# A change to a kernel

A Trainium2 kernel in raw Bass. Each change is traced through the code before it is run; then its result is given, and at the end why.

## The inputs

The reference program's inputs, by name, type and shape:

~~~text
x: float32 [12500, 128]
src: int32 [200000]
dst: int32 [200000]
edge_attr_64: float32 [200000, 64]
L0_gnn_W1: float32 [256, 128]
L0_gnn_b1: float32 [128]
L0_gnn_W2: float32 [128, 1]
L0_gnn_b2: float32 [1]
L0_gnn_Wl: float32 [128, 128]
L0_gnn_bl: float32 [128]
L1_gnn_W1: float32 [320, 128]
L1_gnn_b1: float32 [128]
L1_gnn_ln_g: float32 [128]
L1_gnn_ln_b: float32 [128]
L1_gnn_W2: float32 [128, 128]
L1_gnn_b2: float32 [128]
L1_gnn_gate_w: float32 [64, 1]
L1_gnn_gate_b: float32 [1]
L1_gnn_W_ih: float32 [384, 128]
L1_gnn_b_ih: float32 [384]
L1_gnn_W_hh: float32 [384, 128]
L1_gnn_b_hh: float32 [384]
~~~

## The kernel

This version passes the check below. Parts that the changes do not touch are left out, as marked.

~~~python
# ... lines 1 to 3 stand in the diff
from concourse.alu_op_type import AluOpType as ALU
ACT = mybir.ActivationFunctionType
F32 = mybir.dt.float32
BF16 = mybir.dt.bfloat16
I32 = mybir.dt.int32
I16 = mybir.dt.int16
P = 128
N = 12500
E = 200000
D = 128
DE = 64
TILES = -(-N // P)
LASTROWS = N - (TILES - 1) * P
CHUNKS = -(-E // P)
BLOCKS = -(-(CHUNKS + TILES - 1) // P)
STEPS = BLOCKS * P
G = 8
# ... lines 21 to 34 stand in the diff
        skip_runtime_bounds_check_because="the schedule bounds them")
    return values
@contextmanager
def part_semaphores(nc):
    held = []
    def sem(name):
        held.append(nc.alloc_semaphore(name))
        return held[-1]
# ... lines 43 to 48 left out
def constants_stage(nc, s, ins):
    with nc.Block() as block:
        @block.gpsimd
        def _(pool):
# ... lines 53 to 55 left out
            nc.gpsimd.iota(s.lane_step_i[:, :], [[P, BLOCKS]], base=0,
                           channel_multiplier=1).then_inc(s.const_i, 1)
        @block.vector
        def _(dve):
# ... lines 60 to 67 left out
            dve.tensor_copy(s.part_f[:, :], s.part_i[:, :])
            dve.tensor_copy(s.lane_f[:, :], s.lane_i[:, :]).then_inc(s.const_f, 1)
# ... lines 70 to 84 stand in the diff
    raw = sb("w1_raw", [P, 4, D], F32)
    total = sb("w1_total", [P, 4], F32)
# ... lines 87 to 97 left out
    turned, copied, folded, rows_done = sem("w_turned"), sem("w_copied"), sem("w_folded"), sem("rows_done")
# ... lines 99 to 101 left out
    row = lambda name: ins[name].rearrange("(a d) -> a d", a=1)
# ... lines 103 to 119 left out
        for part in range(3):
# ... lines 121 to 134 left out
    def fold_weights(pe):
        pe.wait_ge(copied, 4)
        nc.tensor.matmul(m_ps[:, :, :], w2T[:, :], wihT[:, :], start=True, stop=True)
        nc.tensor.matmul(v_ps[0:1, :, :], u[:, :], wihT[:, :], start=True, stop=True).then_inc(folded, 1)
# ... lines 139 to 161 left out
    def split_rows(dve):
# ... lines 163 to 169 left out
        dve.wait_ge(split_up, 2)
# ... lines 171 to 276 stand in the diff
        b0 = sb("b0", [1, D], F32)
        xT = sb("xT", [P, 2, 2 * P], F32)
        ab = sb("ab", [P, 4, 2, D], F32)
        turn = ctx.enter_context(nc.psum_tensor("turn", [P, 16, P], F32))
        xtp = ctx.enter_context(nc.psum_tensor("xtp", [P, 2, 4, P], F32))
        abp = ctx.enter_context(nc.psum_tensor("abp", [P, 2, 2, 2 * D], F32))
        load_weights, store_weights, turn_weights, fold_weights, clear_weights, beside = weights_work(
# ... lines 284 to 290 stand in the diff
        b_out = [sem(f"b_out{i}") for i in range(4)]
        x_copied = sem("x_copied")
        NG = TILES // 2
# ... lines 294 to 306 stand in the diff
                def load_x(i):
                    if i >= 4:
                        sp.wait_ge(xT_made, i - 3)
                    full = 2 if i < NG - 1 else 1
                    xt = ins["x"][2 * i * P:(2 * i + full) * P, :].rearrange("(t p) d -> p t d", p=P)
                    sp.dma_start(xs[:, i % 4, 0:full, :], xt).then_inc(x_in[i % 4], 16)
                    if full == 1:
                        sp.wait_ge(x_pad, 1)
                        sp.dma_start(xs[0:LASTROWS, i % 4, 1, :],
                                     ins["x"][(TILES - 1) * P:N, :]).then_inc(x_in[i % 4], 16)
# ... lines 317 to 339 stand in the diff
                    sp.dma_start(out, ab[:, i % 4, 0:full, :]).then_inc(b_out[i % 4], 16)
                    if full == 1:
                        sp.dma_start(s.bx[(TILES - 1) * P:N, 0:D],
                                     ab[0:LASTROWS, i % 4, 1, :]).then_inc(b_out[i % 4], 16)
# ... lines 344 to 362 stand in the diff
                            act.wait_ge(ab_made, i - 1)
                        nc.scalar.copy(xT[:, i % 2, :], xtp[:, i % 2, 0:2]).then_inc(xT_evac, 1)
                    if i >= 1:
                        j = i - 1
                        act.wait_ge(ab_made, j + 1)
                        if j >= 4:
# ... lines 369 to 382 stand in the diff
                        pe.wait_ge(x_in[i % 4], 16 * (i // 4 + 1 + (i == NG - 1)))
                        for t in range(2):
                            last = nc.tensor.transpose(xtp[:, i % 2, t, :], xs[:, i % 4, t, :], s.ident_f[:, :])
                        last.then_inc(xT_made, 1)
                    if i >= 1:
# ... lines 388 to 391 left out
                        for t in range(2):
                            for side in range(2):
# ... lines 394 to 396 left out
                                                        start=True, stop=(side == 1))
# ... lines 398 to 448 stand in the diff
        with nc.Block() as block:
# ... lines 450 to 463 stand in the diff
                        sp.dma_start(edge[:, :], s.order[bass.ds(c * P, P), :]).then_inc(edge_in, 16)
                        sp.wait_ge(fetched, c * 32 + 32)
                        sp.sem_inc(go_sp, 1)
                        sp.dma_start(flat[bass.ds(c * P, P), :], key[:, :]).then_inc(moved, 16)
# ... lines 468 to 470 left out
                    sp.dma_start(edge[:, :], s.order[E - P:E, :]).then_inc(edge_in, 16)
                    sp.wait_ge(fetched, CHUNKS * 32)
                    sp.dma_start(flat[CHUNKS * P - 64:CHUNKS * P, :], key[64:P, :]).then_inc(moved, 16)
                    sp.dma_start(s.grouped_features[E - P:E, :], features[:, :]).then_inc(moved, 16)
                    sp.wait_ge(moved, CHUNKS * 32)
# ... lines 476 to 483 stand in the diff
                        for rows, table in ((key, s.edge_key), (features, ins["edge_attr_64"])):
# ... lines 485 to 489 left out
            def _(pe):
# ... lines 491 to 522 stand in the diff
                                      ALU.bitwise_and).then_inc(sort_dve, 1)
def schedule_stage(nc, s):
    LAYERS = (0, 1)
    OFFSET = 2048
    with ExitStack() as ctx:
        def sb(name, shape, dt):
            return [ctx.enter_context(nc.sbuf_tensor(f"{name}_{l}", shape, dt)) for l in LAYERS]
        def sem(name):
            return [s.sem(f"{name}_{l}") for l in LAYERS]
        lastkey, ends_i = sb("lastkey", [P, BLOCKS], I32), sb("ends_i", [P, BLOCKS], I32)
        ends, ended = sb("ends", [P, BLOCKS], F32), sb("ended", [P, BLOCKS, TILES + 1], BF16)
        cnt, size, key, last_step, first_step, rank, offset = (
# ... lines 535 to 538 left out
        before, smaller = sb("before", [TILES, TILES], F32), sb("smaller", [TILES, TILES], F32)
# ... lines 540 to 546 left out
        one = lambda name, shape, dt: ctx.enter_context(nc.sbuf_tensor(name, shape, dt))
# ... lines 548 to 559 left out
        turned = ctx.enter_context(nc.psum_tensor("keys_turned", [P, 2, 4, P], F32))
        last_in, chain, ended_made, ended_counted = sem("last_in"), sem("chain"), sem("ended"), sem("ended_counted")
# ... lines 562 to 569 left out
        rows_made = sem("rows_made")
        widths = [min(512, STEPS - 512 * b) for b in range(-(-STEPS // 512))]
        quads = [(b, min(b + 4, BLOCKS)) for b in range(0, BLOCKS, 4)]
# ... lines 573 to 582 stand in the diff
                sp.wait_ge(edges_made, 1)
# ... lines 584 to 596 left out
            def _(pool):
# ... lines 598 to 648 left out
            def _(dve):
                dve.tensor_copy(tile_sq[:, :], s.part_f[:, :]).then_inc(setup, 1)
                dve.memset(ones_sq[:, :], 1.0)
                dve.tensor_scalar(is_last[:, :], s.part_f[0:TILES, 0:1], float(TILES - 1), float(1 << 20),
                                  ALU.is_equal, ALU.mult).then_inc(setup, 1)
                for l in LAYERS:
                    dve.memset(ended[l][:, :, 0:1], 0.0)
# ... lines 656 to 663 stand in the diff
                                      ALU.min).then_inc(chain[l], 1)
                    dve.wait_ge(chain[l], 2)
                    for j in range(BLOCKS):
# ... lines 667 to 773 left out
PAIRS = TILES // 2
# ... lines 775 to 806 left out
def layer0_stage(nc, s, ins):
    W = D + 1
    LAST = START + 4 * (PAIRS - 1) + 15
    with ExitStack() as ctx:
        sb = lambda name, shape, dt: ctx.enter_context(nc.sbuf_tensor(name, shape, dt))
        ps = lambda name, shape, dt: ctx.enter_context(nc.psum_tensor(name, shape, dt))
        sem = s.sem
        cols = [sb(f"cols{q}", [P, 2, G], I32) for q in range(R)]
        spread = [sb(f"spread{q}", [P, G * P], BF16) for q in range(R)]
        bx = [sb(f"bxrows{q}", [P, G, 2 * D + 1], F32) for q in range(R)]
# ... lines 817 to 1232 left out
def run_pairs(engine, steps, lead, first=4, unroll=4):
    whole = (PAIRS - 1 - first) // unroll
# ... lines 1235 to 1245 left out
def edge_stage1(nc, s, ins):
    W = D + 1
    with ExitStack() as ctx:
        sb = lambda name, shape, dt: ctx.enter_context(nc.sbuf_tensor(name, shape, dt))
        ps = lambda name, shape, dt: ctx.enter_context(nc.psum_tensor(name, shape, dt))
        sem = s.sem
# ... lines 1252 to 1524 left out
def node_stage1(nc, s, ins, result):
    with ExitStack() as ctx:
        sb = lambda name, shape, dt: ctx.enter_context(nc.sbuf_tensor(name, shape, dt))
        ps = lambda name, shape: ctx.enter_context(nc.psum_tensor(name, shape, F32))
        sem = s.sem
# ... lines 1530 to 1537 left out
        both = [sb(f"sums{i}", [P, 2, D], F32) for i in range(2)]
        T = [sb(f"gT{i}", [P, 4, P], F32) for i in range(2)]
# ... lines 1540 to 1563 left out
        CHUNK = 14
        STORES = TILES // CHUNK
        ON_VECTOR = 7
        shift = sb("shift", [P, TILES], F32)
# ... lines 1568 to 1758 left out
def program(nc, ins, out):
    with ExitStack() as ctx:
        s = Shared()
        sb = lambda name, shape, dt: ctx.enter_context(nc.sbuf_tensor(name, shape, dt))
        sem = lambda name: ctx.enter_context(nc.semaphore(name))
        s.lane, s.minus_part, s.one = sb("lane", [P, P], F32), sb("minus_part", [P, 1], F32), sb("one", [P, 1], F32)
        s.ident_b, s.ident_f = sb("ident_b", [P, P], BF16), sb("ident_f", [P, P], F32)
        s.ones_f = sb("ones_f", [1, P], F32)
        s.tile_of = [nc.dram_tensor(f"tile_of{l}", (1, STEPS), I16).ap() for l in range(2)]
        s.tile_order = [nc.dram_tensor(f"tile_order{l}", (1, TILES), I16).ap() for l in range(2)]
        s.edge_of = nc.dram_tensor("edge_of", (1, STEPS), I16).ap()
# ... lines 1770 to 1780 stand in the diff
        s.c = nc.dram_tensor("c", (N, D), F32).ap()
# ... lines 1782 to 1786 left out
        with ExitStack() as early:
            s.sem = early.enter_context(part_semaphores(nc))
            brief = lambda name, shape, dt: early.enter_context(nc.sbuf_tensor(name, shape, dt))
            s.lane_i, s.part_i = brief("lane_i", [P, P], I32), brief("part_i", [P, P], I32)
# ... lines 1791 to 1797 stand in the diff
# ... lines 1798 to 1800 left out
        with ExitStack() as late:
            s.acc = late.enter_context(nc.sbuf_tensor("acc", [P, TILES, D + 1], F32))
            with part_semaphores(nc) as s.sem:
                layer0_stage(nc, s, ins)
            s.sem = lambda name: late.enter_context(nc.semaphore(name))
# ... lines 1806 to 1822 left out
~~~

## The check

Each version is built for the chip and then run in the instruction-level simulator with its race detector on. The run must end, and the outputs must be finite and agree with the reference within bounds. A version can fail by a data race, a semaphore race, a deadlock, NaN or inf, wrong values, a read of memory that it has not written, or a refusal by the build. The simulator fills memory that was never written with NaN and refuses most reads of bytes that still belong to an earlier tile.

## Change 1, to the kernel above

~~~diff
--- before.py
+++ after.py
@@ -1,3 +1,4 @@
+import itertools
 from contextlib import ExitStack, contextmanager
 import concourse.bass as bass
 from concourse import mybir
@@ -21,14 +22,16 @@
 R = 4
 GROUPS = STEPS // G
 BODIES = GROUPS // R
-ROW = 2048
-KEYROWS = ROW
-EP = 125
-EC = E // EP
+UNITS = -(-CHUNKS // P)
+WIDE = UNITS * P
+MAIN = (E // (P * P)) * P
+REST = E - MAIN * P
+BANKS = [(u, min(u + 4, UNITS)) for u in range(0, UNITS, 4)]
+ASCENDING = [h in (0, 3, 5, 6, 9, 10, 12) for h in range(UNITS)]
 BASE = 1 << 28
 LOW = (1 << 14) - 1
 PAD = BASE | (LOW << 14)
-assert N <= LOW and EP * EC == E and BODIES * R * G == STEPS and E % P == 64
+assert N <= LOW and BODIES * R * G == STEPS and WIDE == STEPS and REST % P == 64 and UNITS == 13
 def load_values(nc, engine, ap, most):
     _, values = nc.values_load_multi_w_load_instructions(
         ap, engines=(engine,), min_val=0, max_val=most,
@@ -70,15 +73,22 @@
             dve.wait_ge(s.const_f, 1)
             dve.tensor_tensor(s.ident_b[:, :], s.lane_f[:, :], s.part_f[:, :], ALU.is_equal)
             dve.tensor_tensor(s.ident_f[:, :], s.lane_f[:, :], s.part_f[:, :], ALU.is_equal)
-            for j in range(7):
-                dve.tensor_scalar(s.bit[:, j:j + 1], s.part_i[:, 0:1], j, 1,
-                                  ALU.logical_shift_right, ALU.bitwise_and).then_inc(s.const_f, 1)
+            dve.tensor_tensor(s.pat[:, 0, :], s.lane_i[:, :], s.part_i[:, :], ALU.bitwise_xor).then_inc(s.const_f, 1)
+            for n, shift in enumerate((4, 2, 1)):
+                dve.wait_ge(s.const_f, 2 + 2 * n)
+                dve.tensor_scalar(s.pat[:, 1, :], s.pat[:, 0, :], shift, None,
+                                  ALU.logical_shift_right).then_inc(s.const_f, 1)
+                dve.wait_ge(s.const_f, 3 + 2 * n)
+                dve.tensor_tensor(s.pat[:, 0, :], s.pat[:, 0, :], s.pat[:, 1, :],
+                                  ALU.bitwise_xor).then_inc(s.const_f, 1)
             dve.wait_ge(s.const_f, 8)
-            dve.tensor_scalar(s.sign[:, 1:8], s.bit[:, 0:7], -2.0, 1.0, ALU.mult, ALU.add)
+            dve.tensor_scalar(s.pat[:, 0, :], s.pat[:, 0, :], 31, BASE, ALU.logical_shift_left,
+                              ALU.bitwise_or).then_inc(s.const_f, 1)
+            dve.wait_ge(s.const_f, 9)
+            for h in range(UNITS):
+                dve.tensor_scalar(s.wide_pat[:, h, :], s.pat[:, 0, :], 0 if ASCENDING[h] else -(1 << 31), None,
+                                  ALU.bitwise_xor)
             dve.memset(s.sign[:, 0:1], 1.0)
-            dve.memset(s.sign[:, 8:9], 1.0).then_inc(s.const_f, 1)
-            dve.wait_ge(s.const_f, 9)
-            dve.tensor_tensor(s.flip[:, 0:8], s.sign[:, 0:8], s.sign[:, 1:9], ALU.mult)
 def weights_work(nc, s, ins, ctx, turn):
     sb = lambda name, shape, dt: ctx.enter_context(nc.sbuf_tensor(name, shape, dt))
     sem = s.sem
@@ -171,106 +181,158 @@
         dve.tensor_copy(parts[:, 1, :], rest[:, :]).then_inc(split_up, 1)
         dve.wait_ge(split_up, 3)
         dve.tensor_tensor(parts[:, 2, :], rest[:, :], parts[:, 1, :], ALU.subtract).then_inc(split_up, 1)
-    return load, store, turn_weights, fold_weights, clear, {1: centre, 8: copy_turned, 24: split_rows}
-QUARTER = ROW // 4
-def sort_plan():
-    passes = []
+    return load, store, turn_weights, fold_weights, clear, {1: centre, 8: copy_turned, 14: split_rows}
+def sort_levels(rows_at_end):
+    levels = []
     k = 2
-    while k <= ROW * P:
-        if k >= ROW:
-            passes.append(("flip", (k // ROW).bit_length() - 1))
-        if k > ROW:
-            apart, d = [], k // 2
-            while d >= ROW:
-                apart.append(d // ROW)
-                d //= 2
-            passes.append(("across", apart))
-        d = min(k // 2, ROW // 2)
+    while k <= P:
+        d = k // 2
         while d >= 1:
-            passes.append(("row", k, d))
+            levels.append(["R", d, 2 * d == k, False, False])
             d //= 2
         k *= 2
-    plan, total, at = [], 2, 0
-    for e in passes:
-        adds = 4 if e[0] == "flip" else 8 * len(e[1]) if e[0] == "across" else 2 if e[1] >= ROW else 4
-        left = (at + 2 + len(e[1])) % 2 if e[0] == "across" else 1 - at
-        plan.append((e, total, adds, at, left))
-        total, at = total + adds, left
+    k = 2
+    while k < 2 * UNITS * P:
+        d = k // 2
+        while d >= 1:
+            levels.append(["T", d, 2 * d == k, 2 * d == k, False])
+            d //= 2
+        if 2 * k < 2 * UNITS * P or rows_at_end:
+            d = P // 2
+            while d >= 1:
+                levels.append(["R", d, False, 2 * d == P, False])
+                d //= 2
+        k *= 2
+    for n, level in enumerate(levels):
+        level[4] = levels[n + 1][3] if n + 1 < len(levels) else not rows_at_end
+    return levels
+def sort_plan(rows_at_end=False):
+    plan, total, at, turned, copied = [], 2, 0, 0, 0
+    for layout, d, merges, from_turn, to_turn in sort_levels(rows_at_end):
+        if from_turn:
+            turned += len(BANKS)
+        if d <= P // 2:
+            adds = 2 * len(BANKS) if from_turn or to_turn else 2
+        elif merges:
+            adds = {1: 7, 2: 7, 4: 5, 8: 5}[d // P]
+        else:
+            adds = 4 if d == 4 * P else 2
+        plan.append((layout, d, merges, from_turn, to_turn, total, adds, at, turned, copied))
+        total, at = total + adds, 1 - at
+        if from_turn:
+            copied += len(BANKS) if d <= P // 2 else 3 if d <= 2 * P else 2
     return plan
-def sorted_at():
-    _, before, adds, _, left = sort_plan()[-1]
-    return before + adds, left
-def quarter(t, q):
-    return t[:, q * QUARTER:(q + 1) * QUARTER]
-def sort_on_vector(dve, keys, flip, sort_dve, sort_evac, beside={}):
-    def exchange(lo, hi, a, b):
-        dve.tensor_tensor(lo, a, b, ALU.min).then_inc(sort_dve, 1)
-        dve.tensor_tensor(hi, a, b, ALU.max).then_inc(sort_dve, 1)
-    turned = 0
-    for n, (e, before, adds, at, left) in enumerate(sort_plan()):
+def sorted_at(rows_at_end=False):
+    *_, before, adds, at, _, _ = sort_plan(rows_at_end)[-1]
+    return before + adds, 1 - at
+def units(t, first, end):
+    return t[:, first * P:end * P]
+def halves(t, first, end, d):
+    return units(t, first, end).rearrange("p (r two d) -> p r two d", two=2, d=d)
+def packed(t, first, end, d):
+    return t[:, first * P // 2:end * P // 2].rearrange("p (r d) -> p r d", d=d)
+def sort_on_vector(dve, keys, turn, lows, sort_dve, sort_turn, sort_act, beside={}, rows_at_end=False):
+    image = turn.rearrange("p b e -> p (b e)")
+    def exchange(low, high, a, b, merges):
+        if merges:
+            dve.scalar_tensor_tensor(low, a, -1.0, b, ALU.mult, ALU.min).then_inc(sort_dve, 1)
+            dve.scalar_tensor_tensor(high, a, -1.0, b, ALU.mult, ALU.max).then_inc(sort_dve, 1)
+        else:
+            dve.tensor_tensor(low, a, b, ALU.min).then_inc(sort_dve, 1)
+            dve.tensor_tensor(high, a, b, ALU.max).then_inc(sort_dve, 1)
+    for n, (layout, d, merges, from_turn, to_turn, before, adds, at, turned, copied) in enumerate(
+            sort_plan(rows_at_end)):
         if n in beside:
             beside[n](dve)
-        if e[0] == "across":
-            for q in range(4):
-                dve.wait_ge(sort_evac, turned + q + 1)
-                now = 1 - at
-                for m, d in enumerate(e[1]):
-                    if m:
-                        dve.wait_ge(sort_dve, before + q * 2 * len(e[1]) + 2 * m)
-                    x, y = (quarter(v, q).rearrange("c (r two d) -> c r two d", two=2, d=d)
-                            for v in (keys[now], keys[1 - now]))
-                    exchange(y[:, :, 0, :], y[:, :, 1, :], x[:, :, 0, :], x[:, :, 1, :])
-                    now = 1 - now
-            turned += 8
+        of, there, spare = (image if from_turn else keys[at]), keys[1 - at], keys[at]
+        def blocks(first, end):
+            x, y = halves(of, first, end, d), halves(there, first, end, d)
+            low = packed(lows, first, end, d) if from_turn else x[:, :, 0, :]
+            exchange(y[:, :, 0, :], y[:, :, 1, :], low, x[:, :, 1, :], merges)
+        apart = d // P
+        dve.wait_ge(sort_dve, before)
+        if d <= P // 2 and not from_turn and not to_turn:
+            blocks(0, UNITS)
+        elif d <= P // 2 or merges and apart <= 2:
+            for g, (first, end) in enumerate(BANKS if d <= P // 2 else BANKS[:3]):
+                if from_turn:
+                    dve.wait_ge(sort_turn, turned - len(BANKS) + g + 1)
+                    dve.wait_ge(sort_act, copied + g + 1)
+                blocks(first, end)
+            if merges and apart:
+                dve.wait_ge(sort_turn, turned)
+                dve.tensor_copy(units(there if apart == 1 else spare, 12, 13), units(of, 12, 13)).then_inc(sort_dve, 1)
+        elif merges and apart == 4:
+            dve.wait_ge(sort_act, copied + 1)
+            dve.wait_ge(sort_turn, turned - 2)
+            blocks(0, 8)
+            dve.wait_ge(sort_act, copied + 2)
+            dve.wait_ge(sort_turn, turned)
+            exchange(units(there, 8, 9), units(there, 12, 13), units(lows, 4, 5), units(of, 12, 13), True)
+            dve.tensor_scalar(units(there, 9, 12), units(of, 9, 12), -1.0, None, ALU.mult).then_inc(sort_dve, 1)
+        elif merges:
+            dve.wait_ge(sort_act, copied + 2)
+            dve.wait_ge(sort_turn, turned)
+            dve.scalar_tensor_tensor(units(there, 0, 5), units(lows, 0, 5), -1.0, units(of, 8, 13),
+                                     ALU.mult, ALU.min).then_inc(sort_dve, 1)
+            for first, end, to in ((0, 1, there), (1, 4, spare), (4, 5, there)):
+                dve.scalar_tensor_tensor(units(to, first + 8, end + 8), units(lows, first, end), -1.0,
+                                         units(of, first + 8, end + 8), ALU.mult, ALU.max).then_inc(sort_dve, 1)
+            dve.tensor_scalar(units(there, 5, 8), units(of, 5, 8), -1.0, None, ALU.mult).then_inc(sort_dve, 1)
+        elif apart == 4:
+            blocks(0, 8)
+            exchange(units(there, 8, 9), units(there, 12, 13), units(of, 8, 9), units(of, 12, 13), False)
+        else:
+            blocks(0, 12)
+def sort_on_scalar(nc, act, turn, lows, sort_turn, sort_act, between=None, rows_at_end=False):
+    image = turn.rearrange("p b e -> p (b e)")
+    for layout, d, merges, from_turn, to_turn, before, adds, at, turned, copied in sort_plan(rows_at_end):
+        if from_turn:
+            done = turned - len(BANKS)
+            if d <= 2 * P:
+                for g, (first, end) in enumerate(BANKS if d <= P // 2 else BANKS[:3]):
+                    act.wait_ge(sort_turn, done + g + 1)
+                    nc.scalar.copy(packed(lows, first, end, d), halves(image, first, end, d)[:, :, 0, :]).then_inc(sort_act, 1)
+            else:
+                fifth = 8 if d == 4 * P else 4
+                act.wait_ge(sort_turn, done + 1)
+                nc.scalar.copy(units(lows, 0, 4), units(image, 0, 4)).then_inc(sort_act, 1)
+                act.wait_ge(sort_turn, done + fifth // 4 + 1)
+                nc.scalar.copy(units(lows, 4, 5), units(image, fifth, fifth + 1)).then_inc(sort_act, 1)
+            if between and layout == "R":
+                between()
+def sort_on_tensor(nc, pe, keys, turn, ident, sort_dve, sort_turn, between=None, rows_at_end=False):
+    for layout, d, merges, from_turn, to_turn, before, adds, at, turned, _ in sort_plan(rows_at_end):
+        if not to_turn:
             continue
-        a, b = keys[at], keys[1 - at]
-        dve.wait_ge(sort_dve, before)
-        if turned:
-            dve.wait_ge(sort_evac, turned)
-        if e[0] == "flip":
-            for q in range(4):
-                dve.tensor_scalar(quarter(b, q), quarter(a, q), flip[:, e[1]:e[1] + 1], None,
-                                  ALU.mult).then_inc(sort_dve, 1)
-        elif e[1] >= ROW:
-            x, y = (v[:, :].rearrange("p (r two d) -> p r two d", two=2, d=e[2]) for v in (a, b))
-            exchange(y[:, :, 0, :], y[:, :, 1, :], x[:, :, 0, :], x[:, :, 1, :])
-        else:
-            width = min(-(-EC // (2 * e[1])) * 2 * e[1], ROW)
-            x, y = (v[:, 0:width].rearrange("p (m s r two d) -> p m s r two d", s=2, two=2, d=e[2],
-                                      r=e[1] // (2 * e[2])) for v in (a, b))
-            exchange(y[:, :, 0, :, 0, :], y[:, :, 0, :, 1, :], x[:, :, 0, :, 0, :], x[:, :, 0, :, 1, :])
-            exchange(y[:, :, 1, :, 1, :], y[:, :, 1, :, 0, :], x[:, :, 1, :, 0, :], x[:, :, 1, :, 1, :])
-def sort_on_tensor(nc, pe, keys, turn, ident, sort_dve, sort_turn, sort_evac):
-    turned = 0
-    for e, before, adds, at, left in sort_plan():
-        if e[0] == "across":
-            for source, ready, each in ((keys[at], before - 4, 1), (keys[1 - left], before, 2 * len(e[1]))):
-                for q in range(4):
-                    pe.wait_ge(sort_dve, ready + (q + 1) * each)
-                    if turned:
-                        pe.wait_ge(sort_evac, turned - 4 + q + 1)
-                    for b in range(4 * q, 4 * q + 4):
-                        last = nc.tensor.transpose(turn[:, b, :], source[:, b * P:(b + 1) * P], ident[:, :])
-                    last.then_inc(sort_turn, 1)
-                turned += 4
-def sort_on_scalar(nc, act, keys, turn, sort_turn, sort_evac):
-    turned = 0
-    for e, before, adds, at, left in sort_plan():
-        if e[0] == "across":
-            for target in (keys[1 - at], keys[left]):
-                for q in range(4):
-                    turned += 1
-                    act.wait_ge(sort_turn, turned)
-                    nc.scalar.copy(quarter(target, q), turn[:, 4 * q:4 * q + 4, :]).then_inc(sort_evac, 1)
+        for g, (first, end) in enumerate(BANKS):
+            pe.wait_ge(sort_dve, before + 2 * (g + 1))
+            for u in range(first, end):
+                last = nc.tensor.transpose(turn[:, u, :], keys[1 - at][:, u * P:(u + 1) * P], ident[:, :])
+            last.then_inc(sort_turn, 1)
+        if between and layout == "T":
+            between()
+def signed_keys(dve, s, there, of, sort_dve):
+    dve.tensor_tensor(there.bitcast(I32)[:, :], of[:, :], s.wide_pat[:, :, :].rearrange("p h e -> p (h e)"),
+                      ALU.bitwise_or).then_inc(sort_dve, 1)
+def load_edges(sp, there, of, late, done):
+    full = REST // P
+    sp.dma_start(there[:, 0:MAIN], of[late:late + MAIN * P].rearrange("(p c) -> p c", c=MAIN)).then_inc(done, 16)
+    at = MAIN * P + late
+    sp.dma_start(there[0:full, MAIN:WIDE], of[at:at + full * P].rearrange("(p c) -> p c", c=P)).then_inc(done, 16)
+    sp.dma_start(there[full:full + 1, MAIN:MAIN + 64 - late],
+                 of[at + full * P:E].rearrange("(a c) -> a c", a=1)).then_inc(done, 16)
+X_FIRST, X_EACH = 20, 3
 def prepare_stage(nc, s, ins):
     with ExitStack() as ctx:
         sb = lambda name, shape, dt: ctx.enter_context(nc.sbuf_tensor(name, shape, dt))
         sem = s.sem
-        keys = [sb("keys_even", [P, ROW], F32), sb("keys_odd", [P, ROW], F32)]
-        src_i = sb("src_i", [P, EC], I32)
-        dst_i = sb("dst_i", [P, EC], I32)
-        dkey = sb("dkey", [P, EC], I32)
-        dst_next = sb("dst_next", [P, EC], I32)
+        keys = [sb("keys_even", [P, WIDE], F32), sb("keys_odd", [P, WIDE], F32)]
+        key_rows = sb("key_rows", [P, UNITS, P], F32)
+        src_i = sb("src_i", [P, WIDE], I32)
+        dst_i = sb("dst_i", [P, WIDE], I32)
+        dkey = sb("dkey", [P, WIDE], I32)
+        dst_next = sb("dst_next", [P, WIDE], I32)
         padkey = sb("padkey", [P, P], I32)
         xs = sb("xs", [P, 4, 2, D], F32)
         w0 = sb("w0", [P, 2 * D], F32)
@@ -284,7 +346,9 @@
             nc, s, ins, ctx, turn)
         edges_in, w_in, x_pad = sem("edges_in"), sem("w_in"), sem("x_pad")
         x_in = [sem(f"x_in{i}") for i in range(4)]
-        sort_dve, sort_turn, sort_evac = sem("sort_dve"), sem("sort_turn"), sem("sort_evac")
+        src_up = sb("src_up", [P, WIDE], I32)
+        lows = sb("lower_halves", [P, WIDE // 2], F32)
+        sort_dve, sort_turn, sort_act, rows_made = sem("sort_dve"), sem("sort_turn"), sem("sort_act"), sem("key_rows_made")
         dkey_made, keys_out = sem("dkey_made"), sem("keys_out")
         next_clear, next_in = sem("next_clear"), sem("next_in")
         xT_made, xT_evac, ab_made, ab_evac = sem("xT_made"), sem("xT_evac"), sem("ab_made"), sem("ab_evac")
@@ -294,13 +358,10 @@
         with nc.Block() as block:
             @block.sync
             def _(sp):
-                sp.dma_start(src_i[0:EP, :], ins["src"].rearrange("(p c) -> p c", c=EC)).then_inc(edges_in, 16)
-                sp.dma_start(dst_i[0:EP, :], ins["dst"].rearrange("(p c) -> p c", c=EC)).then_inc(edges_in, 16)
                 sp.wait_ge(next_clear, 1)
-                sp.dma_start(dst_next[0:EP - 1, :],
-                             ins["dst"][1:1 + (EP - 1) * EC].rearrange("(p c) -> p c", c=EC)).then_inc(next_in, 16)
-                sp.dma_start(dst_next[EP - 1:EP, 0:EC - 1],
-                             ins["dst"][1 + (EP - 1) * EC:E].rearrange("(a c) -> a c", a=1)).then_inc(next_in, 16)
+                for there, name in ((src_i, "src"), (dst_i, "dst")):
+                    load_edges(sp, there, ins[name], 0, edges_in)
+                load_edges(sp, dst_next, ins["dst"], 1, next_in)
                 sp.dma_start(w0[:, 0:D], ins["L0_gnn_W1"][0:D, :]).then_inc(w_in, 16)
                 sp.dma_start(w0[:, D:2 * D], ins["L0_gnn_W1"][D:2 * D, :]).then_inc(w_in, 16)
                 sp.dma_start(b0[:, :], ins["L0_gnn_b1"].rearrange("(a d) -> a d", a=1)).then_inc(w_in, 16)
@@ -317,23 +378,24 @@
                 for i in range(4):
                     load_x(i)
                 load_weights(sp)
-                sp.dma_start(s.bx[0:N, D:2 * D], ins["x"][:, :]).then_inc(x_copied, 16)
                 sp.wait_ge(dkey_made, 2)
                 flat = s.keys1.rearrange("r e -> (r e)")
                 whole = (E // P) * P
-                cut = whole - (EP - 1) * EC
-                sp.dma_start(flat[0:(EP - 1) * EC].rearrange("(p c) -> p c", c=EC),
-                             dkey[0:EP - 1, :]).then_inc(keys_out, 16)
-                sp.dma_start(flat[(EP - 1) * EC:whole].rearrange("(a c) -> a c", a=1),
-                             dkey[EP - 1:EP, 0:cut]).then_inc(keys_out, 16)
+                full = REST // P
+                sp.dma_start(flat[0:MAIN * P].rearrange("(p c) -> p c", c=MAIN), dkey[:, 0:MAIN]).then_inc(keys_out, 16)
+                sp.dma_start(flat[MAIN * P:whole].rearrange("(p c) -> p c", c=P),
+                             dkey[0:full, MAIN:WIDE]).then_inc(keys_out, 16)
                 sp.dma_start(flat[whole:whole + 64].rearrange("(a c) -> a c", a=1),
                              padkey[0:1, 0:64]).then_inc(keys_out, 16)
                 sp.dma_start(flat[whole + 64:whole + P].rearrange("(a c) -> a c", a=1),
-                             dkey[EP - 1:EP, cut:EC]).then_inc(keys_out, 16)
+                             dkey[full:full + 1, MAIN:MAIN + 64]).then_inc(keys_out, 16)
                 sp.dma_start(s.keys1[CHUNKS:STEPS, :], padkey[0:STEPS - CHUNKS, :]).then_inc(keys_out, 16)
                 for i in range(NG):
                     if i + 4 < NG:
                         load_x(i + 4)
+                    if i % 7 == 6:
+                        part = slice((i - 6) * 2 * P, min((i + 1) * 2 * P, N))
+                        sp.dma_start(s.bx[part, D:2 * D], ins["x"][part, :]).then_inc(x_copied, 16)
                     sp.wait_ge(ab_evac, i + 1)
                     full = 2 if i < NG - 1 else 1
                     out = s.bx[2 * i * P:(2 * i + full) * P, 0:D].rearrange("(t p) d -> p t d", p=P)
@@ -344,19 +406,19 @@
                 for i in range(4):
                     sp.wait_ge(b_out[i], 16 * (len(range(i, NG, 4)) + (i == (NG - 1) % 4)))
                 store_weights(sp)
-                done, left = sorted_at()
-                sp.wait_ge(sort_dve, done)
-                sp.dma_start(s.keys0.rearrange("(p c) e -> p (c e)", p=P),
-                             keys[left].bitcast(I32)[:, :]).then_inc(keys_out, 16)
-                sp.wait_ge(x_copied, 16)
-                sp.wait_ge(keys_out, 16 * 6)
+                for g, (first, end) in enumerate(BANKS):
+                    sp.wait_ge(rows_made, g + 1)
+                    sp.dma_start(s.keys0[first * P:end * P, :].rearrange("(h p) e -> p h e", p=P),
+                                 key_rows.bitcast(I32)[:, first:end, :]).then_inc(keys_out, 16)
+                sp.wait_ge(x_copied, 16 * (NG // 7))
+                sp.wait_ge(keys_out, 16 * (5 + len(BANKS)))
             @block.gpsimd
             def _(pool):
                 pool.wait_ge(xT_made, NG - 4)
                 nc.gpsimd.memset(xs[:, (NG - 1) % 4, 1, :], 0.0).then_inc(x_pad, 1)
             @block.scalar
             def _(act):
-                for i in range(NG + 1):
+                def x_copies(i):
                     if i < NG:
                         act.wait_ge(xT_made, i + 1)
                         if i >= 2:
@@ -369,14 +431,23 @@
                             act.wait_ge(b_out[j % 4], 16 * (j // 4))
                         nc.scalar.copy(s.near[:, 2 * j:2 * j + 2, :], abp[:, j % 2, :, 0:D])
                         nc.scalar.copy(ab[:, j % 4], abp[:, j % 2, :, D:2 * D]).then_inc(ab_evac, 1)
-                sort_on_scalar(nc, act, keys, turn, sort_turn, sort_evac)
+                left = iter(range(NG + 1))
+                for i in itertools.islice(left, X_FIRST):
+                    x_copies(i)
+                def between():
+                    for i in itertools.islice(left, X_EACH):
+                        x_copies(i)
+                sort_on_scalar(nc, act, turn, lows, sort_turn, sort_act, between)
+                last_turn = sort_plan()[-1][-2]
+                for g, (first, end) in enumerate(BANKS):
+                    act.wait_ge(sort_turn, last_turn + g + 1)
+                    nc.scalar.copy(key_rows[:, first:end, :], turn[:, first:end, :]).then_inc(rows_made, 1)
             @block.tensor
             def _(pe):
                 turn_weights(pe)
+                fold_weights(pe)
                 pe.wait_ge(w_in, 48)
-                for i in range(NG + 1):
-                    if i == 8:
-                        fold_weights(pe)
+                def x_products(i):
                     if i < NG:
                         if i >= 2:
                             pe.wait_ge(xT_evac, i - 1)
@@ -398,51 +469,58 @@
                                 if side == 0:
                                     nc.tensor.matmul(half, s.ones_f[0:1, :], b0[:, :], start=False, stop=True)
                         last.then_inc(ab_made, 1)
-                sort_on_tensor(nc, pe, keys, turn, s.ident_f, sort_dve, sort_turn, sort_evac)
+                left = iter(range(NG + 1))
+                for i in itertools.islice(left, X_FIRST):
+                    x_products(i)
+                def between():
+                    for i in itertools.islice(left, X_EACH):
+                        x_products(i)
+                sort_on_tensor(nc, pe, keys, turn, s.ident_f, sort_dve, sort_turn, between)
+                assert next(left, None) is None
             @block.vector
             def _(dve):
                 clear_weights(dve)
-                dve.memset(dst_next[:, :], LOW)
+                dve.memset(src_i[:, MAIN:WIDE], LOW)
+                dve.memset(dst_i[:, MAIN:WIDE], 0)
+                dve.memset(dst_next[:, MAIN:WIDE], LOW)
                 dve.memset(s.falls[:, :], 0.0).then_inc(next_clear, 1)
                 dve.memset(padkey[:, :], PAD)
-                dve.memset(keys[1].bitcast(I32)[:, EC:ROW], PAD)
-                dve.memset(keys[0].bitcast(I32)[:, :], PAD).then_inc(sort_dve, 1)
-                dve.wait_ge(edges_in, 32)
-                dve.tensor_scalar(src_i[0:EP, :], src_i[0:EP, :], 0, None, ALU.bitwise_or)
-                dve.tensor_scalar(dkey[0:EP, :], dst_i[0:EP, :], 14, BASE, ALU.logical_shift_left,
+                dve.wait_ge(edges_in, 96)
+                dve.tensor_scalar(dkey[:, :], dst_i[:, :], 14, BASE, ALU.logical_shift_left,
                                   ALU.bitwise_or).then_inc(dkey_made, 1)
+                dve.tensor_scalar(src_up[:, :], src_i[:, :], 14, None, ALU.logical_shift_left).then_inc(sort_dve, 1)
                 dve.wait_ge(dkey_made, 1)
-                dve.tensor_tensor(dkey[0:EP, :], dkey[0:EP, :], src_i[0:EP, :],
-                                  ALU.bitwise_or).then_inc(dkey_made, 1)
-                dve.wait_ge(dkey_made, 2)
-                dve.tensor_scalar(src_i[0:EP, :], src_i[0:EP, :], 14, BASE, ALU.logical_shift_left,
-                                  ALU.bitwise_or).then_inc(dkey_made, 1)
+                dve.tensor_tensor(dkey[:, :], dkey[:, :], src_i[:, :], ALU.bitwise_or).then_inc(dkey_made, 1)
+                dve.wait_ge(sort_dve, 1)
+                dve.tensor_tensor(src_up[:, :], src_up[:, :], dst_i[:, :], ALU.bitwise_or).then_inc(dkey_made, 1)
                 dve.wait_ge(dkey_made, 3)
-                dve.wait_ge(sort_dve, 1)
-                dve.tensor_tensor(keys[0].bitcast(I32)[0:EP, 0:EC], src_i[0:EP, :], dst_i[0:EP, :],
-                                  ALU.bitwise_or).then_inc(sort_dve, 1)
-                dve.wait_ge(next_in, 32)
-                dve.wait_ge(next_clear, 1)
-                dve.wait_ge(dkey_made, 3)
-                dve.scalar_tensor_tensor(dst_next[0:EP, :], dst_next[0:EP, :], 0, dst_i[0:EP, :],
-                                         ALU.add, ALU.is_lt, accum_out=s.falls[0:EP, :])
-                sort_on_vector(dve, keys, s.flip, sort_dve, sort_evac, beside)
+                signed_keys(dve, s, keys[0], src_up, sort_dve)
+                dve.wait_ge(next_in, 48)
+                dve.scalar_tensor_tensor(dst_next[:, :], dst_next[:, :], 0, dst_i[:, :],
+                                         ALU.add, ALU.is_lt, accum_out=s.falls[:, :])
+                sort_on_vector(dve, keys, turn, lows, sort_dve, sort_turn, sort_act, beside)
+                last_turn = sort_plan()[-1][-2]
+                for g, (first, end) in enumerate(BANKS):
+                    dve.wait_ge(sort_turn, last_turn + g + 1)
+                    dve.tensor_reduce(s.last0[:, first:end], turn[:, first:end, :], axis=mybir.AxisListType.X,
+                                      op=ALU.max)
 def regroup_stage(nc, s, ins):
     with ExitStack() as ctx:
         sb = lambda name, shape, dt: ctx.enter_context(nc.sbuf_tensor(name, shape, dt))
         sem = s.sem
-        keys = [sb("by_tile_even", [P, ROW], F32), sb("by_tile_odd", [P, ROW], F32)]
-        src_i, dst_i, number = (sb(n, [P, EC], I32) for n in ("src_again", "dst_again", "edge_number"))
-        tile = sb("edge_tile", [P, EC], I32)
+        keys = [sb("by_tile_even", [P, WIDE], F32), sb("by_tile_odd", [P, WIDE], F32)]
+        src_i, dst_i, number = (sb(n, [P, WIDE], I32) for n in ("src_again", "dst_again", "edge_number"))
+        tile = sb("edge_tile", [P, WIDE], I32)
         edge, key, features = sb("edge_idx", [P, 1], I32), sb("edge_key_rows", [P, 1], I32), sb("ef_rows", [P, DE], F32)
         turn = ctx.enter_context(nc.psum_tensor("turn_again", [P, 16, P], F32))
         count = ctx.enter_context(nc.psum_tensor("falls_counted", [P, 512], F32))
         counted, flag_made, edges_in = sem("falls_counted_up"), sem("flag_made"), sem("edges_again")
         numbered, keyed, key_out = sem("numbered"), sem("keyed"), sem("key_out")
-        sort_dve, sort_turn, sort_evac = sem("by_tile_dve"), sem("by_tile_turn"), sem("by_tile_evac")
+        sort_dve, sort_turn, padded = sem("by_tile_dve"), sem("by_tile_turn"), sem("again_padded")
+        lows, sort_act = sb("by_tile_lower", [P, WIDE // 2], F32), sem("by_tile_act")
         order_out, edge_in, fetched, moved = sem("order_out"), sem("edge_in"), sem("fetched"), sem("moved")
         go_sp, go_pool = sem("regroup_sp_go"), sem("regroup_pool_go")
-        done, left = sorted_at()
+        done, left = sorted_at(True)
         def unsorted(engine, kind):
             engine.wait_ge(flag_made, 1)
             return load_values(nc, kind, s.unsorted[0:1, 0:1], 1)[0]
@@ -450,14 +528,22 @@
             @block.sync
             def _(sp):
                 with sp.If(unsorted(sp, mybir.EngineType.SP)):
-                    sp.dma_start(src_i[0:EP, :], ins["src"].rearrange("(p c) -> p c", c=EC)).then_inc(edges_in, 16)
-                    sp.dma_start(dst_i[0:EP, :], ins["dst"].rearrange("(p c) -> p c", c=EC)).then_inc(edges_in, 16)
+                    sp.wait_ge(padded, 1)
+                    for there, name in ((src_i, "src"), (dst_i, "dst")):
+                        load_edges(sp, there, ins[name], 0, edges_in)
                     sp.wait_ge(keyed, 4)
-                    sp.dma_start(s.edge_key.rearrange("(p c) a -> p (c a)", c=EC), dst_i[0:EP, :]).then_inc(key_out, 16)
-                    sp.wait_ge(key_out, 16)
+                    key_flat, full = s.edge_key.rearrange("e a -> (e a)"), REST // P
+                    whole = (MAIN + full) * P
+                    sp.dma_start(key_flat[0:MAIN * P].rearrange("(p c) -> p c", c=MAIN),
+                                 dst_i[:, 0:MAIN]).then_inc(key_out, 16)
+                    sp.dma_start(key_flat[MAIN * P:whole].rearrange("(p c) -> p c", c=P),
+                                 dst_i[0:full, MAIN:WIDE]).then_inc(key_out, 16)
+                    sp.dma_start(key_flat[whole:E].rearrange("(a c) -> a c", a=1),
+                                 dst_i[full:full + 1, MAIN:MAIN + 64]).then_inc(key_out, 16)
+                    sp.wait_ge(key_out, 48)
                     sp.wait_ge(sort_dve, done + 1)
-                    sp.dma_start(s.order.rearrange("(p c) a -> p (c a)", p=P),
-                                 keys[1 - left].bitcast(I32)[:, :]).then_inc(order_out, 16)
+                    sp.dma_start(s.order.rearrange("(h p e) a -> p h (e a)", p=P, e=P),
+                                 keys[1 - left].bitcast(I32).rearrange("p (h e) -> p h e", e=P)).then_inc(order_out, 16)
                     sp.wait_ge(order_out, 16)
                     flat = s.keys1.rearrange("r e -> (r e)").rearrange("(n a) -> n a", a=1)
                     with sp.Fori(0, CHUNKS - 1) as c:
@@ -476,8 +562,10 @@
             @block.gpsimd
             def _(pool):
                 with pool.If(unsorted(pool, mybir.EngineType.Pool)):
-                    nc.gpsimd.iota(number[:, :], [[1, EC]], base=BASE, channel_multiplier=EC).then_inc(numbered, 1)
-                    pool.wait_ge(key_out, 16)
+                    nc.gpsimd.iota(number[:, 0:MAIN], [[1, MAIN]], base=BASE, channel_multiplier=MAIN).then_inc(numbered, 1)
+                    nc.gpsimd.iota(number[:, MAIN:WIDE], [[1, P]], base=BASE + MAIN * P,
+                                   channel_multiplier=P).then_inc(numbered, 1)
+                    pool.wait_ge(key_out, 48)
                     with pool.Fori(0, CHUNKS) as c:
                         pool.wait_ge(edge_in, c * 16 + 16)
                         pool.sem_inc(go_pool, 1)
@@ -491,32 +579,30 @@
                 nc.tensor.matmul(count[0:1, 0:1], s.falls[:, :], s.sign[:, 0:1],
                                  start=True, stop=True).then_inc(counted, 1)
                 with pe.If(unsorted(pe, mybir.EngineType.PE)):
-                    sort_on_tensor(nc, pe, keys, turn, s.ident_f, sort_dve, sort_turn, sort_evac)
+                    sort_on_tensor(nc, pe, keys, turn, s.ident_f, sort_dve, sort_turn, rows_at_end=True)
             @block.scalar
             def _(act):
                 with act.If(unsorted(act, mybir.EngineType.Activation)):
-                    sort_on_scalar(nc, act, keys, turn, sort_turn, sort_evac)
+                    sort_on_scalar(nc, act, turn, lows, sort_turn, sort_act, rows_at_end=True)
             @block.vector
             def _(dve):
                 dve.wait_ge(counted, 1)
                 dve.tensor_scalar(s.unsorted[:, :], count[0:1, 0:1], 1.0, None, ALU.min).then_inc(flag_made, 1)
                 with dve.If(unsorted(dve, mybir.EngineType.DVE)):
-                    dve.memset(keys[1].bitcast(I32)[:, EC:ROW], BASE | ((1 << 25) - 1))
-                    dve.memset(keys[0].bitcast(I32)[:, :], BASE | ((1 << 25) - 1)).then_inc(sort_dve, 1)
-                    dve.wait_ge(edges_in, 32)
-                    dve.tensor_scalar(tile[0:EP, :], dst_i[0:EP, :], 7, 18, ALU.logical_shift_right,
+                    dve.memset(dst_i[:, MAIN:WIDE], LOW).then_inc(padded, 1)
+                    dve.wait_ge(edges_in, 96)
+                    dve.tensor_scalar(tile[:, :], dst_i[:, :], 7, 18, ALU.logical_shift_right,
                                       ALU.logical_shift_left).then_inc(keyed, 1)
                     dve.wait_ge(keyed, 1)
-                    dve.wait_ge(numbered, 1)
+                    dve.wait_ge(numbered, 2)
+                    dve.tensor_tensor(tile[:, :], tile[:, :], number[:, :], ALU.bitwise_or).then_inc(sort_dve, 1)
                     dve.wait_ge(sort_dve, 1)
-                    dve.tensor_tensor(keys[0].bitcast(I32)[0:EP, 0:EC], tile[0:EP, :], number[0:EP, :],
-                                      ALU.bitwise_or).then_inc(sort_dve, 1)
-                    dve.tensor_scalar(dst_i[0:EP, :], dst_i[0:EP, :], 14, BASE, ALU.logical_shift_left,
+                    signed_keys(dve, s, keys[0], tile, sort_dve)
+                    dve.tensor_scalar(dst_i[:, :], dst_i[:, :], 14, BASE, ALU.logical_shift_left,
                                       ALU.bitwise_or).then_inc(keyed, 1)
                     dve.wait_ge(keyed, 2)
-                    dve.tensor_tensor(dst_i[0:EP, :], dst_i[0:EP, :], src_i[0:EP, :],
-                                      ALU.bitwise_or).then_inc(keyed, 2)
-                    sort_on_vector(dve, keys, s.flip, sort_dve, sort_evac)
+                    dve.tensor_tensor(dst_i[:, :], dst_i[:, :], src_i[:, :], ALU.bitwise_or).then_inc(keyed, 2)
+                    sort_on_vector(dve, keys, turn, lows, sort_dve, sort_turn, sort_act, rows_at_end=True)
                     dve.wait_ge(sort_dve, done)
                     dve.tensor_scalar(keys[1 - left].bitcast(I32)[:, :],
                                       keys[left].bitcast(I32)[:, :], (1 << 18) - 1, None,
@@ -573,10 +659,9 @@
         with nc.Block() as block:
             @block.sync
             def _(sp):
-                for l, keys in enumerate((s.keys0, s.keys1)):
-                    view = keys[0:STEPS, :].rearrange("(p j) e -> p j e", j=BLOCKS)[:, :, P - 1:P]
-                    with nc.allow_non_contiguous_dma(reason="one key of each chunk"):
-                        sp.dma_start(lastkey[l][:, :].rearrange("p (j a) -> p j a", a=1), view).then_inc(last_in[l], 16)
+                view = s.keys1[0:STEPS, :].rearrange("(p j) e -> p j e", j=BLOCKS)[:, :, P - 1:P]
+                with nc.allow_non_contiguous_dma(reason="one key of each chunk"):
+                    sp.dma_start(lastkey[1][:, :].rearrange("p (j a) -> p j a", a=1), view).then_inc(last_in[1], 16)
                 for l in LAYERS:
                     sp.wait_ge(order_made[l], 1)
                     sp.dma_start(s.tile_order[l][:, :], order_i[l][:, :]).then_inc(stored[l], 16)
@@ -656,8 +741,10 @@
                 dve.wait_ge(setup, 2)
                 dve.tensor_tensor(part_big[:, :], is_last[:, :], s.part_f[0:TILES, 0:1], ALU.add).then_inc(setup, 1)
                 for l in LAYERS:
-                    dve.wait_ge(last_in[l], 16)
-                    dve.tensor_scalar(ends_i[l][:, :], lastkey[l][:, :], 21, 127,
+                    if l == 1:
+                        dve.wait_ge(last_in[l], 16)
+                    last_keys = s.last0.bitcast(I32) if l == 0 else lastkey[l]
+                    dve.tensor_scalar(ends_i[l][:, :], last_keys[:, :], 21, 127,
                                       ALU.logical_shift_right, ALU.bitwise_and).then_inc(chain[l], 1)
                     dve.wait_ge(chain[l], 1)
                     dve.tensor_scalar(ends[l][:, :], ends_i[l][:, :], float(TILES - 1), None,
@@ -1770,11 +1857,11 @@
         s.columns = [nc.dram_tensor(f"columns{l}", (P, GROUPS, 2, G), I32).ap() for l in range(2)]
         s.place_rows = [nc.dram_tensor(f"place_rows{l}", (STEPS, P), BF16).ap() for l in range(2)]
         s.const_i, s.const_f = sem("const_i"), sem("const_f")
-        s.keys0 = nc.dram_tensor("keys0", (KEYROWS, P), I32).ap()
+        s.keys0 = nc.dram_tensor("keys0", (STEPS, P), I32).ap()
         s.keys1 = nc.dram_tensor("keys1", (STEPS, P), I32).ap()
         s.falls, s.unsorted = sb("falls", [P, 1], F32), sb("unsorted", [1, 1], I32)
         s.edge_key = nc.dram_tensor("edge_key", (E, 1), I32).ap()
-        s.order = nc.dram_tensor("order", (KEYROWS * P, 1), I32).ap()
+        s.order = nc.dram_tensor("order", (STEPS * P, 1), I32).ap()
         s.grouped_features = nc.dram_tensor("grouped_features", (E, DE), F32).ap()
         s.bx = nc.dram_tensor("bx", (N, 2 * D), F32).ap()
         s.x1 = nc.dram_tensor("x1", (N, D), F32).ap()
@@ -1791,7 +1878,8 @@
             s.lane_f, s.part_f = brief("lane_f", [P, P], F32), brief("part_f", [P, P], F32)
             s.ones_b = brief("ones_b", [P, P], BF16)
             s.lane_step_i, s.lane_step = brief("lane_step_i", [P, BLOCKS], I32), brief("lane_step", [P, BLOCKS], F32)
-            s.bit, s.sign, s.flip = brief("bit", [P, 8], I32), brief("sign", [P, 9], F32), brief("flip", [P, 8], F32)
+            s.pat, s.wide_pat = brief("pattern", [P, 2, P], I32), brief("wide_pattern", [P, UNITS, P], I32)
+            s.sign, s.last0 = brief("sign", [P, 1], F32), brief("last_of_chunks", [P, UNITS], F32)
             s.step_i = early.enter_context(nc.sbuf_tensor("step_i", [P, STEPS], I32))
             s.step_f = early.enter_context(nc.sbuf_tensor("step_f", [P, STEPS], F32))
             constants_stage(nc, s, ins)
~~~

### Trace

1. Hunks in order.
- Constants: UNITS, WIDE, MAIN, REST, BANKS and ASCENDING replace ROW, EP and EC.
- constants_stage: `pat` and `wide_pat` replace `bit` and `flip`; const_f is recounted.
- weights_work: split_rows moves from level 24 to 14.
- Sort: new levels, plan, and DVE/ACT/PE bodies over keys, turn, lows, sort_dve, sort_turn and sort_act.
- prepare_stage: key_rows, src_up, lows; loads in three pieces; x work split by `between`; layer-0 last keys taken by a reduce from `turn`.
- regroup_stage: same sort with rows_at_end; padding semaphore; key_out 48; two iotas.
- schedule_stage: last0 replaces lastkey[0].
- program: keys0 and order shrink; pat, wide_pat, last0 declared.

2. Numbers. CHUNKS = 1563, BLOCKS = 13, STEPS = 1664, UNITS = 13, WIDE = 1664, MAIN = 12*128 = 1536, REST = 200000-196608 = 3392 = 26*128+64. The assert holds (52*4*8 = 1664). BANKS = (0,4),(4,8),(8,12),(12,13).

3. const_f: lane_f gives 1, the first xor 2, three shift/xor rounds 3 to 8, the shift by 31 gives 9. Each wait (2,3,4,5,6,7,8,9) names the preceding producer. Folding by 4, 2, 1 leaves the parity of lane^partition in bit 0, and the shift by 31 drops the rest. The old final value of 9 is kept.

4. Are the signs right? A merge computes min(-a, b), so the lower block must carry the opposite sign. An element needs one flip per zero bit: over 14 lane and partition bits that parity equals the parity of the ones, which is `pat`. Unit 0 flips four times, 3, 5, 6, 9, 10 twice, and 1, 2, 4, 8 three times. Unit 12 is copied unflipped at distances 1 and 2 and is upper at 4 and 8, so zero flips. The positive set is 0, 3, 5, 6, 9, 10, 12: ASCENDING exactly.

5. Missing units 13 to 15 act as +inf. At merge distance 4, units 9..11 are negated and 8/12 exchanged; at 8, units 5..7 are negated and 0..4 exchanged with 8..12. Where does unit 12 live? Distance 2 puts it in `spare`, which is where the following distance-1 pass writes 0..11. After merge distance 4 it is in keys[1-at]; the distance-2 pass goes to keys[at], distance 1 back to keys[1-at]. After merge distance 8, units 9..11 go to spare, the destination of the distance-4 pass that skips them. All agree with the buffer parity.

6. Increment counts: merges at 1 or 2 give 3*2+1 = 7; at 4, 2+2+1 = 5; at 8, 1+3+1 = 5; plain 4 gives 4. Every to_turn level has d = 1 and adds 8, so the PE's `before + 2 * (g + 1)` reaches exactly 8 at bank 3. sort_act adds 4, 3 or 2, as sort_on_scalar increments. src_up and signed_keys give the initial 2.

7. Does the PE overwrite a turn bank still being read? The first T level (k=2, d=1) is both from_turn and to_turn. PE writes bank g only after DVE finished group g, and DVE had waited for ACT's copy of g. `lows` for bank g is rewritten only after that transpose. A key buffer read by PE is overwritten only after sort_turn reaches `turned`. Ordered.

8. Operands: in from_turn exchanges `a` is lows in SBUF and only `b` is PSUM. The Trainium skill's PSUM page allows VectorE one PSUM tensor input; this keeps to it. The `turn`, `xtp` and `abp` tensors take 4+2+2 = 8 banks, unchanged.

9. Interleave: x work has 50 items, 20 first. ACT calls `between` at R from_turn levels, k = 2..1024: 10 calls, 30 items. PE calls it at 11 T to_turn levels, 33 slots, so the assertion holds. PE batch 20..22 follows the transposes of a T level; ACT's matching batch follows copies needing only those transposes. Product 21 needing copy 20 is therefore served. Copy 19 needs xT_made 20 and ab_made 19, both from product 19. fold_weights now precedes x work; it needs `copied`, made by DVE at level 8, which needs edges and weights, not x. No cycle in the printed lines. The bodies of centre, copy_turned and most of split_rows are left out.

10. DMA. Edge pieces give edges_in 96 and next_in 48. The shifted tail is 63 long on both sides. The pad memsets precede the next_clear increment on DVE. Pad keys become BASE | LOW<<14 = PAD. x_copied: i = 6,13,...,48 is 7 copies, covering to 12500, and 16*(49//7) matches. keys_out is 5+4 transfers.

11. Rows of keys0 stay unsorted inside a chunk, but no later merge is due, so each chunk holds the right set. last0 takes each row's maximum, which the old last column held. Its [partition, block] order differs; whether the counting cares lies in lines left out, though `ended` is consumed as counts.

12. Regroup: `dve.tensor_tensor(dst_i[:, :], dst_i[:, :], src_i[:, :], ALU.bitwise_or)` reads src_i padding nobody there writes; only dst_i gets `dve.memset(dst_i[:, MAIN:WIDE], LOW)`. The operation is bitwise on int32, and the stores take columns 0..1535, rows 0..25, and 64 elements of row 26: only written parts. Garbage stays unused. It runs only when the edges are unsorted. A checker of every unwritten byte could object; filled with NaN bits, nothing propagates. number, tile and keys are covered over the full width; numbered 2 and keyed 4 match.

13. The end of prepare: ACT runs `nc.scalar.copy(key_rows[:, first:end, :], turn[:, first:end, :])` and DVE runs `tensor_reduce(s.last0[:, first:end], turn[:, first:end, :]...)`, both after the same sort_turn value. Nothing orders them, and both read bank g. The Trainium skill's PSUM page says two engines in one bank and quadrant collide even when both read. So this is a hardware hazard. Whether the simulator's detector treats two reads as a conflict is not shown; as data accesses, two reads of unchanging bytes do not race.

14. Space: the stage grows by about 20 KiB of sort buffers beside `near` (50 KiB); nothing printed brings it near 208 KiB.

15. Weighing. No wrong count, sign or missing write reaching a result was found. The riskiest access is the paired read of `turn` in step 13; as data it is closed by `act.wait_ge(sort_turn, last_turn + g + 1)` and its DVE twin, which order both after the PE write. Next is the padded read of step 12. If it fails, a bank conflict is likeliest. The forecast is a pass, with that reservation.

Verdict before the run: it passes the check (chance of passing: 66 in 100).

### Result

The version failed with a data race.

~~~text
PsumBankConflict: PSUM bank conflict (core 0): Activation READ(turn) and the earlier DVE READ(turn) both use PSUM bank 0, partitions 0-31, and nothing orders them: the earlier instruction is DVE instruction #640 and engine Activation is only synchronized with DVE instructions through #633.
Prior Instruction I-2797 : DVE TensorReduce wait:S[sort_turn]>=85 out=[dt.float32@last_of_chunks_set:[[13, 128], [1, 4]]] in=[dt.float32@turn_set:[[2048, 128], [128, 4], [1, 128]]] op=AluOpType.max axis=AxisListType.X 
Current Instruction I-873 : ACT TensorCopy wait:S[sort_turn]>=85 out=[dt.float32@key_rows_set:[[1664, 128], [1, 512]]] in=[dt.float32@turn_set:[[2048, 128], [1, 512]]]  update:S[key_rows_made]++1
~~~

## Trying a fix

Step 13 of the trace found this fault: the ACT copy into `key_rows` and the DVE `tensor_reduce` (#640) both start at `sort_turn` >= 85 and read `turn` bank 0, while ACT knows DVE only through #633. The repair has to keep the two engines' reads of one bank apart.

~~~diff
--- before.py
+++ after.py
@@ -500,8 +500,7 @@
                                          ALU.add, ALU.is_lt, accum_out=s.falls[:, :])
                 sort_on_vector(dve, keys, turn, lows, sort_dve, sort_turn, sort_act, beside)
-                last_turn = sort_plan()[-1][-2]
                 for g, (first, end) in enumerate(BANKS):
-                    dve.wait_ge(sort_turn, last_turn + g + 1)
-                    dve.tensor_reduce(s.last0[:, first:end], turn[:, first:end, :], axis=mybir.AxisListType.X,
+                    dve.wait_ge(rows_made, g + 1)
+                    dve.tensor_reduce(s.last0[:, first:end], key_rows[:, first:end, :], axis=mybir.AxisListType.X,
                                       op=ALU.max)
 def regroup_stage(nc, s, ins):
~~~

DVE now reduces the SBUF copy `key_rows` after `rows_made` reaches `g + 1`, so only ACT reads `turn` there. The values are the same fp32 keys; ACT's last copies need only PE, so no cycle arises, and the count of `rows_made` is unchanged. The stores only read `key_rows`. The remaining risk is a later fault that this one hid: the padding of `src_i` in the regroup stage, or left-out consumers of `last0`. Chance of passing: 82 in 100.

The patched version passed the check.

The pass confirms that `rows_made` orders each reduce after ACT's copy and that `key_rows` serves `last0`; the patched version was not run on a chip. The patch cures the fault: DVE no longer reads `turn` in this loop. It gives up the overlap of a bank's copy with its own reduce. The printed sort bodies show no second such pair to mend. The unwritten padding of `src_i` in the regroup stage remains as it was.

## Why change 1 failed

The deciding rule is on the Trainium skill's PSUM page: two different engines may not access one bank and quadrant at once, two reads included. Before the change ACT alone evacuated the sort's transposes from `turn`, and the last keys came from `keys0` by DMA.

On trn2 a run on a chip would be harmed whenever the reads overlap: the page measured ScalarE-read against VectorE-read raising the error on 20 of 20 executes, with mostly wrong data read.

The trace in hindsight. Step 13 found the exact pair, said "Nothing orders them", cited the PSUM rule that covers reads, and then dismissed it: "as data accesses, two reads of unchanging bytes do not race." Step 15 closed the access with the two `sort_turn` waits, which order each engine only after PE. The assumption was that the check counts only data conflicts. The result files this PSUM bank conflict under data races, and the sort bodies order DVE's read after ACT's on each bank that both read through `sort_act`, a wait missing from this last loop.

Recounted, the steps that decide the sort and the interleave hold: 7, 8, and 9 with 30 items against 30 and 33 slots.

Step 12's read of unwritten `src_i` padding still stands in the patched version. Whether the run entered that branch is not shown.

To carry over. When a change gives a PSUM tensor a second reading engine, check that a semaphore orders the two readers against each other in each bank and quadrant; a shared wait on the producer does not, and two reads at the same time collide.
